# A change to a kernel

A Trainium2 kernel in Tile. Each change is traced through the code before it is run; then its result is given, and at the end why.

## The inputs

From the reference program:

~~~python
kernel_name = 'mk_gps_d4_gnn_r32_3acf6d'
~~~

The reference program's inputs, by name, type and shape:

~~~text
x: float32 [3125, 256]
src: int32 [50000]
dst: int32 [50000]
edge_weight: float32 [50000]
node_vec: float32 [3125]
L0_gnn_weight: float32 [256, 256]
L0_gnn_bias: float32 [256]
L0_mix_Wq: float32 [256, 256]
L0_mix_bq: float32 [256]
L0_mix_Wk: float32 [256, 256]
L0_mix_bk: float32 [256]
L0_mix_Wv: float32 [256, 256]
L0_mix_bv: float32 [256]
L0_mix_Wo: float32 [256, 256]
L0_mix_bo: float32 [256]
L0_mix_W1: float32 [256, 1024]
L0_mix_b1: float32 [1024]
L0_mix_W2: float32 [1024, 256]
L0_mix_b2: float32 [256]
L0_mix_ln1_g: float32 [256]
L0_mix_ln1_b: float32 [256]
L0_mix_ln2_g: float32 [256]
L0_mix_ln2_b: float32 [256]
L0_ffn_Wr: float32 [256, 8]
L0_ffn_br: float32 [8]
L0_ffn_W1: float32 [8, 256, 256]
L0_ffn_b1: float32 [8, 256]
L0_ffn_g1: float32 [8, 256]
L0_ffn_be1: float32 [8, 256]
L0_ffn_m1: float32 [8, 256]
L0_ffn_v1: float32 [8, 256]
L0_ffn_W2: float32 [8, 256, 256]
L0_ffn_b2: float32 [8, 256]
L0_ffn_g2: float32 [8, 256]
L0_ffn_be2: float32 [8, 256]
L0_ffn_m2: float32 [8, 256]
L0_ffn_v2: float32 [8, 256]
L0_ffn_Wo: float32 [8, 256, 256]
L0_ffn_bo: float32 [8, 256]
L1_gnn_W1: float32 [512, 256]
L1_gnn_a_src1: float32 [1, 4, 128]
L1_gnn_a_dst1: float32 [1, 4, 128]
L1_gnn_b1: float32 [512]
L1_gnn_W2: float32 [256, 512]
L1_gnn_a_src2: float32 [1, 1, 256]
L1_gnn_a_dst2: float32 [1, 1, 256]
L1_gnn_b2: float32 [256]
L1_mix_kln_weight: float32 [8, 1, 32]
L1_mix_kln_bias: float32 [8, 1, 32]
L1_mix_vln_weight: float32 [8, 1, 32]
L1_mix_vln_bias: float32 [8, 1, 32]
L1_ffn_Wr: float32 [256, 8]
L1_ffn_W1s: float32 [256, 1024]
L1_ffn_b1s: float32 [1024]
L1_ffn_W2s: float32 [1024, 256]
L1_ffn_b2s: float32 [256]
L1_ffn_W1p: float32 [8, 256, 1024]
L1_ffn_b1p: float32 [8, 1024]
L1_ffn_W2p: float32 [8, 1024, 256]
L1_ffn_b2p: float32 [8, 256]
L2_gnn_W1: float32 [256, 256]
L2_gnn_a_src1: float32 [4, 64]
L2_gnn_a_dst1: float32 [4, 64]
L2_gnn_b1: float32 [256]
L2_gnn_W2: float32 [256, 256]
L2_gnn_a_src2: float32 [1, 256]
L2_gnn_a_dst2: float32 [1, 256]
L2_gnn_b2: float32 [256]
L2_mix_t: float32 [4]
L2_mix_w_qkv: float32 [256, 384]
L2_mix_mem_kv: float32 [2, 4, 32, 4]
L2_mix_w_out: float32 [128, 256]
L2_mix_b_out: float32 [256]
L2_mix_g_out: float32 [256]
L2_mix_g_pre: float32 [256]
L2_ffn_attention_mask: float32 [8, 1, 1, 128]
L2_ffn_wr: float32 [256, 1]
L2_ffn_br: float32 [1]
L2_ffn_w1: float32 [256, 1024]
L2_ffn_b1: float32 [1024]
L2_ffn_w2: float32 [1024, 256]
L2_ffn_b2: float32 [256]
L3_gnn_gat_w: float32 [256, 256]
L3_gnn_gat_a_src: float32 [4, 64]
L3_gnn_gat_a_tgt: float32 [4, 64]
L3_gnn_gat_b: float32 [256]
L3_gnn_ln_local_g: float32 [256]
L3_gnn_ln_local_b: float32 [256]
L3_gnn_ln_global_g: float32 [256]
L3_gnn_ln_global_b: float32 [256]
L3_gnn_ln2_g: float32 [256]
L3_gnn_ln2_b: float32 [256]
L3_gnn_in_proj_w: float32 [512, 256]
L3_gnn_conv_w: float32 [256, 4]
L3_gnn_conv_b: float32 [256]
L3_gnn_x_proj_w: float32 [48, 256]
L3_gnn_dt_proj_w: float32 [256, 16]
L3_gnn_dt_proj_b: float32 [256]
L3_gnn_A_log: float32 [256, 16]
L3_gnn_D_param: float32 [256]
L3_gnn_out_proj_w: float32 [256, 256]
L3_gnn_wl: float32 [256, 256]
L3_gnn_wg: float32 [256, 256]
L3_gnn_ff1_w: float32 [512, 256]
L3_gnn_ff1_b: float32 [512]
L3_gnn_ff2_w: float32 [256, 512]
L3_gnn_ff2_b: float32 [256]
L3_mix_Wq: float32 [256, 256]
L3_mix_Wk: float32 [256, 256]
L3_mix_Wv: float32 [256, 256]
L3_mix_Wm: float32 [256, 256]
L3_mix_W1: float32 [512, 512]
L3_mix_W2: float32 [512, 256]
L3_mix_g1: float32 [256]
L3_mix_b1: float32 [256]
L3_mix_g2: float32 [256]
L3_mix_b2: float32 [256]
L3_ffn_gate_w: float32 [256, 8]
L3_ffn_gate_b: float32 [8]
L3_ffn_w1: float32 [8, 256, 1024]
L3_ffn_b1: float32 [8, 1024]
L3_ffn_w2: float32 [8, 1024, 256]
L3_ffn_b2: float32 [8, 256]
~~~

## The kernel

This version passes the check below. Parts that the changes do not touch are left out, as marked.

~~~python
from contextlib import ExitStack
from itertools import chain
import numpy as np
import concourse.bacc as bacc
import concourse.bass as bass
import concourse.tile as tile
from concourse import mybir
from concourse.bass_utils import run_bass_kernel_spmd
from concourse.masks import make_identity
F32 = mybir.dt.float32
BF16 = mybir.dt.bfloat16
I32 = mybir.dt.int32
AF = mybir.ActivationFunctionType
ALU = mybir.AluOpType
AX = mybir.AxisListType
PSUM = bass.MemoryType.PSUM
DRAM = bass.MemoryType.DRAM
N = 3125
D = 256
E = 50000
P = 125
NT = N // P
KC = D // 128
NG = 5
GB = NT // NG
GW = GB * P
EC = E // P
# ... lines 28 to 32 left out
SLOT = 128
# ... lines 34 to 47 left out
BLK = 2 * P
MAXB = (2 * N + 8 * (BLK - 1)) // BLK
OFTEN = 29
CAP = 489
GROUPS = [(g, min(4, NT - g)) for g in range(0, NT, 4)]
# ... lines 53 to 67 left out
class Net:
    def __init__(self, tc, ins):
        self.tc, self.nc, self.ins = tc, tc.nc, ins
# ... lines 71 to 76 stand in the diff
    def evac(self, out, in_):
        self.flip ^= 1
        if self.flip:
            self.nc.vector.tensor_copy(out, in_)
        else:
            self.nc.scalar.copy(out, in_)
    def weight(self, pool, name, tag=None, view=None):
        ap = self.ins[name] if view is None else view
        k, m = ap.shape
        t = pool.tile([128, k // 128, m], F32, name=tag or name)
        self.nc.sync.dma_start(t, ap.rearrange("(c p) m -> p c m", p=128))
        return t
    def rows(self, pool, name, parts=P, tag=None, view=None):
        ap = self.ins[name] if view is None else view
        m = ap.shape[-1]
        wide = 1 if parts == 1 else 128
        t = pool.tile([wide, m], F32, name=tag or name)
        self.nc.sync.dma_start(t, bass.AP(tensor=ap.tensor, offset=ap.offset, ap=[[0, wide], [1, m]]))
        return t[:parts]
    def parts(self, pool, name):
        nc = self.nc
        x = self.rows(pool, name, 3)
        part = pool.tile([3, x.shape[-1]], BF16, name=name + "_3")
        below = pool.tile([3, 2], F32, name=name + "_b")
        for k in range(2):
            nc.vector.tensor_scalar(below[:, k:k + 1], self.diff[:3, :1], -0.5 - k, None, op0=ALU.is_lt)
            nc.vector.tensor_copy(part, x)
            taken = pool.tile(list(part.shape), F32, name=name + "_t")
            nc.vector.tensor_scalar(taken, part, below[:, k:k + 1], None, op0=ALU.mult)
            nc.vector.tensor_sub(x, x, taken)
        nc.vector.tensor_copy(part, x)
        return part
# ... lines 109 to 115 left out
        shape = list(v.shape)
# ... lines 117 to 124 left out
    def norm_stats(self, pool, x, nt, eps, tag):
        nc = self.nc
        st = pool.tile([P, nt, 6], F32, name=f"{tag}_st")
        mv = pool.tile([P, nt, 2], F32, name=f"{tag}_mv")
        for i in range(nt):
            nc.vector.bn_stats(st[:, i, :], x[:, i, :])
            nc.vector.bn_aggr(mv[:, i, :], st[:, i, :])
        ve = pool.tile([P, nt], F32, name=f"{tag}_ve")
        nc.vector.tensor_scalar(ve, mv[:, :, 1], eps, None, op0=ALU.add)
        rs = pool.tile([P, nt], F32, name=f"{tag}_rs")
        self.rsqrt(pool, rs, ve, tag)
        return mv, rs
    def normed(self, pool, out, x, nt, eps, tag, g=None, b=None):
        nc = self.nc
        mv, rs = self.norm_stats(pool, x, nt, eps, tag)
# ... lines 140 to 145 left out
    def turn(self, psum, out, x, nt, chunks=KC, evac=None):
        for c in range(chunks):
            ps = psum.tile([128, 512], F32, name="ps_turn", tag="mm")
            for j in range(nt):
                self.nc.tensor.transpose(ps[:, j * P:(j + 1) * P], x[:, j, c * 128:(c + 1) * 128],
                                         self.ident[:P, :P])
            (evac or self.evac)(out[:, c, :], ps[:, :nt * P])
# ... lines 153 to 160 left out
    def product(self, ps, lhsT, rhs):
        n = len(lhsT)
        for k in range(n):
            self.nc.tensor.matmul(ps, lhsT[k], rhs[k], start=(k == 0), stop=(k == n - 1))
# ... lines 165 to 176 left out
        self.ident = c.tile([128, 128], F32, name="ident")
        make_identity(nc, self.ident)
        self.X = c.tile([P, NT, D], F32, name="X")
        self.halves(nc.scalar, self.X, self.ins["x"].rearrange("(i p) d -> p i d", p=P))
        self.ones = c.tile([1, 128], F32, name="ones")
# ... lines 182 to 198 left out
        self.listed = c.tile([1, 1], F32, name="listed")
# ... lines 200 to 206 left out
        shape = list(x.shape)
        whole = pool.tile(shape, I32, name=f"{tag}_i")
        nc.vector.tensor_scalar(whole, x, 1.0 / n, 0.25 / n, op0=ALU.mult, op1=ALU.add)
        part = pool.tile(shape, F32, name=f"{tag}_f")
# ... lines 211 to 216 left out
        nc.vector.scalar_tensor_tensor(r, low, float(n), rest, op0=ALU.mult, op1=ALU.add)
    def marks(self, out, values, first, op=ALU.is_equal):
        p, k, w, _ = out.shape
# ... lines 220 to 233 left out
        self.banks = self.sums.enter_context(self.pool("adj_bank", 3, PSUM))
# ... lines 235 to 240 left out
        count = tp.tile([128, 128], F32, name="count")
        nc.gpsimd.iota(count, pattern=[[1, 128]], base=0, channel_multiplier=0,
                       allow_small_or_imprecise_dtypes=True)
        self.count = count
# ... lines 245 to 259 left out
        ps = self.few.tile([128, 512], F32, name="few")
# ... lines 261 to 263 left out
            before = self.found2.tile([P, step // 2, TURNS + 1, 2], BF16, name="before")
# ... lines 265 to 276 left out
        later = tp.tile([NT, NT], F32, name="later")
        nc.vector.tensor_scalar(later, self.diff[:NT, :NT], 0.0, None, op0=ALU.is_gt)
        ps = self.few.tile([128, 512], F32, name="few")
# ... lines 280 to 314 left out
        shape = [P, SC, SLOT]
        held, code = (tp.tile(shape, F32, name=n) for n in ("held", "code"))
# ... lines 317 to 320 left out
        nc.vector.scalar_tensor_tensor(held, dest, 0.0, held, op0=ALU.is_ge, op1=ALU.mult)
        total = tp.tile([P, 1], F32, name="total")
# ... lines 323 to 337 left out
        ps = self.few.tile([128, 512], F32, name="few")
# ... lines 339 to 349 left out
                x = wp.tile([P, 4, D], F32, name="xn")
# ... lines 351 to 359 left out
        ps = self.few.tile([128, 512], F32, name="few")
# ... lines 361 to 393 left out
        shape = [128, LB, SLOT]
        held, dest = (tp.tile(shape, F32, name=n) for n in ("l_held", "l_dest"))
        total = tp.tile([128, 1], F32, name="l_total")
# ... lines 397 to 399 left out
        nc.vector.scalar_tensor_tensor(held, dest, 0.0, held, op0=ALU.is_ge, op1=ALU.mult)
        nc.vector.scalar_tensor_tensor(held, dest, P - 0.5, held, op0=ALU.is_lt, op1=ALU.mult,
                                       accum_out=total)
        nc.vector.scalar_tensor_tensor(dest, dest, 1.0, held, op0=ALU.add, op1=ALU.mult)
# ... lines 404 to 424 left out
        ps = self.few.tile([128, 512], F32, name="few")
# ... lines 426 to 432 left out
        steps = pool.tile([128, 128], BF16, name="steps")
        nc.gpsimd.iota(steps, pattern=[[1, 128]], base=0, channel_multiplier=0,
                       allow_small_or_imprecise_dtypes=True)
# ... lines 436 to 472 left out
        rows = self.adj_rows().rearrange("(h l) d -> l h d", l=P)
# ... lines 474 to 545 left out
            later = ap.tile([P, EC], F32, name="later")
# ... lines 547 to 582 left out
    def layer_input(self, pool=None, xn=None, xnt=None, pp=None):
        if pool is not None:
            xn = pool.tile([P, NT, D], F32, name="XN")
            xnt = pool.tile([128, KC, N], F32, name="XNT")
        with self.pool("li", 2) as wp, ExitStack() as es:
            pp = pp or es.enter_context(self.pool("li_ps", 4, PSUM))
            for g, n in GROUPS:
                self.normed(wp, xn[:, g:g + n, :], self.X[:, g:g + n, :], n, 1e-5, "li")
                self.turn(pp, xnt[:, :, g * P:(g + n) * P], xn[:, g:g + n, :], n)
        return xn, xnt
# ... lines 593 to 600 left out
    def outward(self, *args):
        self.through(self.outward_steps(*args))
    def hidden_steps(self, psum, out, w1, xt, chunks, func, bias=None, scale=None):
# ... lines 604 to 614 left out
    def outward_steps(self, psum, ht, w2, chunks, n, use, bias=None):
# ... lines 616 to 682 left out
    def attention_heads(self, qp, pp, qs, kvs, n):
        nc = self.nc
        o = qp.tile([P, 4, D], F32, name="heads")
        for j in range(n):
            ps = pp.tile([128, 512], F32, name="ps_heads", tag="mm")
            both = ps[:P, :KC * 132].rearrange("p (c f) -> p c f", c=KC)
            for c in range(KC):
                nc.tensor.matmul(both[:, c, :], qs[c][:, j * P:(j + 1) * P], kvs[:, c, :],
                                 start=True, stop=True)
            r = qp.tile([P, KC, 4], F32, name="r", bufs=2)
            nc.vector.tensor_scalar(r, both[:, :, 128:], 1e-6, None, op0=ALU.add)
            nc.vector.reciprocal(r, r)
            nc.vector.tensor_mul(o[:, j, :].rearrange("p (c h d) -> p c h d", c=KC, h=4),
# ... lines 696 to 720 stand in the diff
        b = pool.tile([8, D], F32, name=name)
        nc.sync.dma_start(b, self.ins[name])
        for i in tiles:
            ps = psum.tile([128, 512], F32, name="ps_wt", tag="mm")
            nc.tensor.transpose(ps[:8, :P], w[:, i, :], self.ident[:P, :P])
            wt = pool.tile([8, P], F32, name="wt", bufs=2)
            self.evac(wt, ps[:8, :P])
            ps = psum.tile([128, 512], F32, name="ps_eb", tag="mm")
# ... lines 729 to 731 left out
    def l0_mix(self, xnt):
        nc = self.nc
        with ExitStack() as es:
# ... lines 735 to 740 left out
            g1, c1, g2, c2 = (self.rows(wp, "L0_mix_" + k) for k in ("ln1_g", "ln1_b", "ln2_g", "ln2_b"))
# ... lines 742 to 744 left out
            bo, b2 = (self.parts(wp, "L0_mix_" + k) for k in ("bo", "b2"))
            ones = wp.tile([3, P], BF16, name="ones3")
# ... lines 747 to 772 left out
                    x = kp.tile([P, D], F32, name="xn")
# ... lines 774 to 778 left out
            def close(g, n, h, x1):
                def second(j, ps):
                    nc.vector.tensor_add(x1[:, j, :], ps, x1[:, j, :])
                yield from self.outward_steps(pp, h, w2, 8, n, second, (ones, b2))
                z = kp.tile([P, 4, D], F32, name="z", tag="norm")
                self.centred(kp, z[:, :n, :], x1[:, :n, :], n, "n2")
                z = z[:, :n, :]
                nc.gpsimd.tensor_mul(z, z, g2[:, None, :].to_broadcast([P, n, D]))
                nc.gpsimd.tensor_add(z, z, c2[:, None, :].to_broadcast([P, n, D]))
                nc.gpsimd.tensor_add(self.X[:, g:g + n, :], self.X[:, g:g + n, :], z)
# ... lines 789 to 817 left out
        pre = pool.tile([P, NT], F32, name="pre")
        self.nc.vector.tensor_scalar(pre, self.outdeg, 1.0, None, op0=ALU.max)
# ... lines 820 to 863 left out
    def l0_gnn(self, project, rest, xnt, tp):
        nc = self.nc
        with ExitStack() as es:
# ... lines 867 to 870 left out
            bias = self.rows(wp, "L0_gnn_bias")
            h = project()
            for g in range(NG):
                acc = [pp.tile([128, 512], F32, name=f"agg{b}") for b in range(GB)]
                beyond = kp.tile([P, GB, D + 1], F32, name="beyond", bufs=2)
                self.halves(nc.scalar, beyond, rest[g * GW:(g + 1) * GW, :].rearrange("(b p) d -> p b d", p=P))
                for s in range(NT):
# ... lines 878 to 880 left out
                    nc.scalar.copy(few, a)
                    for b in range(GB):
# ... lines 883 to 892 stand in the diff
                    self.rsqrt(kp, post, post, "post")
                    t = kp.tile([P, D], F32, name="t")
                    nc.vector.scalar_tensor_tensor(t, total[:, :D], post, bias,
                                                   op0=ALU.mult, op1=ALU.add)
                    nc.gpsimd.tensor_add(self.X[:, i, :], self.X[:, i, :], t)
                for b0, n in ((0, 3), (3, 2)):
                    i = g * GB + b0
                    x = kp.tile([P, 3, D], F32, name="xn", bufs=1)
                    self.centred(kp, x[:, :n, :], self.X[:, i:i + n, :], n, "li")
                    self.turn(tp, xnt[:, :, i * P:(i + n) * P], x[:, :n, :], n)
    def load_edges(self, out, matrix, s, g):
        self.halves(self.nc.sync, out, matrix[s * P:(s + 1) * P, g * GW:(g + 1) * GW])
    @staticmethod
    def halves(queue, out, in_):
        queue.dma_start(out[:EVEN], in_[:EVEN])
        queue.dma_start(out[EVEN:], in_[EVEN:])
    def l0_ffn(self, lp, xnt, arrive):
        nc = self.nc
        pre = "L0_ffn_"
        with ExitStack() as es:
            sp = es.enter_context(self.pool("f0"))
            wp = es.enter_context(self.pool("f0_w", 2))
            kp = es.enter_context(self.pool("f0_k", 2))
# ... lines 916 to 923 stand in the diff
                b, g, be, m, v = (self.cols(sp, pre + t + k) for t in ("b", "g", "be", "m", "v"))
                s = sp.tile(list(v.shape), F32, name="bn_s" + k)
# ... lines 926 to 931 left out
                scale.append(s)
                bias.append(b)
# ... lines 934 to 937 left out
            for turn in turns:
                for e in range(8):
# ... lines 940 to 943 left out
                    for g, n in turn:
# ... lines 945 to 949 left out
                        self.hidden(pp, h2[:, :, :w], w2, [h1[:, c, :w] for c in range(KC)],
                                    KC, AF.Relu, bias[1][:, ce], scale[1][:, ce])
                        def use(j, ps):
                            x = self.X[:, g + j, :]
                            nc.vector.scalar_tensor_tensor(x, ps, prob[:, g + j, e:e + 1], x,
                                                           op0=ALU.mult, op1=ALU.add)
                        self.outward(lp, h2, wo, KC, n, use)
                        if e == 1:
                            for _ in range(n):
                                next(more)
                    next(beside, None)
                    if e % 2:
# ... lines 962 to 967 stand in the diff
    def layer0(self):
        over = ExitStack()
        with self.under_way:
# ... lines 971 to 973 left out
            for k, _ in enumerate(self.l0_mix(self.xnt0)):
                if k in (6, 18):
                    next(lists, None)
                for _ in range(2 if k >= NT and k % 3 else 1):
                    next(fill, None)
            self.through(fill)
            self.filling.close()
            self.sums.close()
            lp = over.enter_context(self.pool("out_ps", 3, PSUM))
            project = lambda pool: self.l0_gnn_project(pool, self.xnt0, *scaled, lp)
            left = self.nc.values_load(self.left[0:1, 0:1], min_val=0, max_val=1)
            with self.tc.If(left > 0):
# ... lines 986 to 992 stand in the diff
        self.blank_rows()
        begun = self.begun = ExitStack()
        begun.push(turned)
        temporary = ExitStack()
        wp, kp, acc, gains = self.l1_mix_begin(begun, temporary)
        ends = GROUPS[-1][0], GROUPS[-2][0] + GROUPS[-2][1] - 1
        self.l0_ffn(lp, xnt, lambda pp, g, n: self.l1_arrive(pp, g, n, *ends, xnt, kp, acc, gains))
        temporary.close()
        over.close()
        self.begun_with = wp, acc, xnt
    def folded(self, pool, w, chunks, heads, names, out):
        nc = self.nc
        m = w.shape[-1]
        for k, name in enumerate(names):
            a = self.rows(pool, name, 128, tag=f"fold_a{k}")
            for c in range(chunks):
                t = pool.tile([128, m], F32, name="fold_t", bufs=2)
# ... lines 1010 to 1016 stand in the diff
        cells = heads * (width + 1)
        full = pool.tile([P, NT, cells + (heads if listed else 0)], F32, name=f"{tag}_h")
        h = full[:, :, :cells].rearrange("p i (h c) -> p i h c", h=heads)
# ... lines 1020 to 1028 stand in the diff
                self.product(ps[:P, :m], xs, [w[:, c, :] for c in range(KC)])
                nc.scalar.copy(h[:, i, :, :width], ps[:P, :m].rearrange("p (h c) -> p h c", h=heads))
# ... lines 1031 to 1036 stand in the diff
        with ExitStack() as es:
            mp = es.enter_context(self.pool("gm_m", 4))
            rp = es.enter_context(self.pool("gm_r", 2))
            pp = es.enter_context(self.pool("gm_ps", 4, PSUM))
            self.edge_max(mp, rp, pp, top, al, heads, loops)
        return top
    def edge_max(self, mp, rp, pp, top, al, heads, loops):
        nc = self.nc
        for g in range(NG):
            run = rp.tile([P, heads, GW], F32, name="run")
# ... lines 1047 to 1083 left out
    def gat_sum(self, h, al, c, heads, width, loops, use, spare=2):
        nc = self.nc
        per = min(512 // (width + 1), heads)
        banks = -(-GB * heads // per)
# ... lines 1088 to 1094 left out
            part = sp.tile([P, NT, 3, heads], F32, name="part")
# ... lines 1096 to 1100 left out
                rows = lp.tile([P, 2, heads, GW], F32, name="rows")
# ... lines 1102 to 1111 left out
                def parts(b):
                    return lambda hd: (acc(b, hd)[:, :width], acc(b, hd)[:, width:])
# ... lines 1114 to 1142 left out
    def gat_spans(self, pool, al, heads, listed=False):
# ... lines 1144 to 1163 left out
        nc.vector.tensor_reduce(most, wide, axis=AX.X, op=ALU.max)
# ... lines 1165 to 1169 left out
    def gat(self, h, al, heads, width, loops, use, eps=0.0):
# ... lines 1171 to 1187 left out
    def gat_factors(self, sp, far, al, heads, out=None):
# ... lines 1189 to 1191 left out
        pre = sp.tile([P, NT, heads], F32, name="gpre")
# ... lines 1193 to 1195 left out
        nc.scalar.activation(pre, over, AF.Exp, scale=0.2)
        nc.scalar.activation(over if out is None else out, over, AF.Exp, scale=0.8)
# ... lines 1198 to 1201 left out
        nc.scalar.activation(mine, mine, AF.Exp, scale=-0.8)
        return mine, over, pre
    def gat_lists(self, far, full, h, al, heads, width, loops, use, plan):
# ... lines 1205 to 1214 left out
        with ExitStack() as es:
# ... lines 1216 to 1305 left out
                rows = rp.tile([P, heads, w], F32, name="rows")
# ... lines 1307 to 1348 left out
                turned = mp.tile([128, most * SLOT], BF16, name="turned")
# ... lines 1350 to 1390 left out
            parts = sp.tile([P, NT, 3, heads], BF16, name="parts")
# ... lines 1392 to 1419 left out
            for k, (d, j0) in enumerate(batches):
# ... lines 1421 to 1442 left out
                w = kp.tile([SLOT, batch, heads], F32, name="weight")
# ... lines 1444 to 1460 left out
                if j0 + m == n:
                    if narrow:
# ... lines 1463 to 1470 left out
                        waiting.append(by_tile(x, 0, d, den))
# ... lines 1472 to 1482 left out
        banks = -(-GB * heads // per)
# ... lines 1484 to 1506 left out
            ahead = lp.tile([P, heads, GW], F32, name="rows")
# ... lines 1508 to 1515 left out
                def parts(b):
                    return lambda hd: (acc(b, hd)[:, :width], acc(b, hd)[:, width:])
# ... lines 1518 to 1538 left out
                        ahead = lp.tile([P, heads, GW], F32, name="rows")
# ... lines 1540 to 1555 left out
        pp = es.enter_context(self.pool("gf_ps", 2, PSUM))
# ... lines 1557 to 1579 left out
                rows.append(lp.tile([P, most], F32, name="rows"))
# ... lines 1581 to 1658 left out
    def outcome(steps):
        while True:
            try:
                next(steps)
            except StopIteration as end:
                return end.value
    @staticmethod
    def through(steps):
        for _ in steps or ():
            pass
    def elu(self, pool, x, tag, bufs=None):
# ... lines 1670 to 1673 left out
        nc.scalar.activation(m, m, AF.Copy, bias=-1.0)
        yield
        nc.vector.scalar_tensor_tensor(x, x, 0.0, m, op0=ALU.max, op1=ALU.add)
    def last_weights(self, pool, prefix, wide):
        chunks = wide // 128
        w2 = pool.tile([128, chunks, D + 2], F32, name="w2a")
        self.nc.sync.dma_start(w2[:, :, :D], self.ins[prefix + "W2"].rearrange("(c p) m -> p c m", p=128))
        b1 = self.rows(pool, prefix + "b1")
        with self.pool("tg_f") as fp:
            self.folded(fp, w2[:, :, :D], chunks, 1, [prefix + "a_src2", prefix + "a_dst2"], w2[:, :, D:])
        return w2, b1
# ... lines 1685 to 1737 left out
        self.nc.vector.scalar_tensor_tensor(out, acc, factor, self.heads32, op0=ALU.mult, op1=ALU.mult)
    def l1_mix_begin(self, es, temporary):
        pre = "L1_mix_"
        wp = es.enter_context(self.pool("m1_w", side="right"))
        kp = temporary.enter_context(self.pool("m1", 2, side="right"))
        cp = es.enter_context(self.pool("m1_acc", 1, PSUM, "right"))
        gains = [self.rows(wp, pre + k) for k in ("kln_weight", "kln_bias", "vln_weight", "vln_bias")]
        return wp, kp, cp.tile([128, KC, 256], F32, name="kv"), gains
    def l1_arrive(self, pp, g, n, first, last, xnt, kp, acc, gains):
        nc = self.nc
        kw, kb, vw, vb = gains
        X, out = self.X[:, g:g + n, :], kp.tile([P, 4, D], F32, name="xn")[:, :n, :]
# ... lines 1750 to 1756 left out
        mean, var, std = (kp.tile([P, 32], F32, name=k)[:, :m] for k in ("mean", "var", "std"))
        xc = kp.tile([P, 32, 32], F32, name="xc", bufs=1)[:, :m, :]
        sq = kp.tile([P, 32, 32], F32, name="sq", tag="k", bufs=1)[:, :m, :]
        nc.vector.tensor_reduce(mean, x, axis=AX.X, op=ALU.add)
# ... lines 1761 to 1764 left out
        nc.vector.tensor_reduce(var, sq, axis=AX.X, op=ALU.add)
        nc.vector.tensor_scalar(var, var, 1.0 / 31, 1e-30, op0=ALU.mult, op1=ALU.max)
        nc.scalar.activation(std, var, AF.Sqrt)
        nc.vector.reciprocal(mean, std)
        nc.vector.tensor_mul(mean, mean, var)
        nc.vector.tensor_add(std, std, mean)
# ... lines 1771 to 1776 left out
        v = kp.tile([P, 4, D], F32, name="v", bufs=1)
        for o, w, b in ((k, kw, kb), (v, vw, vb)):
# ... lines 1779 to 1784 stand in the diff
                nc.tensor.matmul(acc[:, c, :128], k[:, j, cs], v[:, j, cs],
                                 start=(g + j == first and c == 0), stop=(g + j == last),
                                 skip_group_check=True)
        yield
    def l1_mix_end(self, wp, acc, xnt):
        nc = self.nc
        with self.pool("m1_ps", 4, PSUM) as pp:
            kv = wp.tile([128, KC, 128], F32, name="kvn")
            for c in range(KC):
                self.head_mask_scaled(kv[:, c, :], acc[:, c, :128], 1.0 / N)
# ... lines 1795 to 1818 left out
    def l1_ffn(self, given):
        nc = self.nc
        pre = "L1_ffn_"
        with ExitStack() as es:
            sp = es.enter_context(self.pool("f1"))
            put = [sp.tile([P, NT], I32, name=f"put{k}") for k in range(2)]
            part = sp.tile([P, 2 * MAXB], F32, name="part")
            index = sp.tile([P, 2 * MAXB], I32, name="index")
# ... lines 1827 to 1831 left out
            with ExitStack() as es2:
# ... lines 1833 to 1874 left out
                for g, n in GROUPS:
# ... lines 1876 to 1879 left out
                    def use(j, ps):
# ... lines 1881 to 1884 left out
            gp = es.enter_context(self.pool("f1_g", 5))
# ... lines 1886 to 1899 left out
            def block(b, x, w1, w2, b1):
# ... lines 1901 to 1905 left out
                def keep(j, ps):
                    nc.scalar.activation(y[:, j, :], ps, AF.Copy, scale=part[:, 2 * b + j:2 * b + j + 1])
                    stores.append(self.scatter(out, index[:, 2 * b + j:2 * b + j + 1], y[:, j, :]))
                self.outward(pp, h, w2, 8, 2, keep)
# ... lines 1910 to 1916 left out
            total = nc.values_load(filled[0:1, 0:1], min_val=0, max_val=MAXB)
            with self.tc.If(total > OFTEN):
# ... lines 1919 to 1931 stand in the diff
        both = pool.tile([P, NT, 8], F32, name="both")
        nc.vector.tensor_scalar(first, rank, 0.0, None, op0=ALU.is_equal)
        nc.vector.tensor_scalar(both, rank, 2.0, None, op0=ALU.is_lt)
        nc.vector.tensor_mul(prob, prob, both)
        total = pool.tile([P, NT], F32, name="total")
        nc.vector.tensor_reduce(total, prob, axis=AX.X, op=ALU.add)
        nc.vector.reciprocal(total, total)
        nc.vector.tensor_mul(prob, prob, total[:, :, None].to_broadcast([P, NT, 8]))
# ... lines 1940 to 1952 left out
        steps = pool.tile([P, NT // 2 + 1], F32, name="steps")
# ... lines 1954 to 1959 left out
        count = pool.tile([P, 8], F32, name="blocks")
# ... lines 1961 to 1964 left out
        turns = pool.tile([P, MAXB], F32, name="turns")
# ... lines 1966 to 1990 left out
    def blank(self, rows, count, parts=8):
        nc = self.nc
        with self.pool("blank") as zp:
            width = count // 128
            zero = zp.tile([128, width // parts], F32, name="zero")
            nc.gpsimd.memset(zero, 0.0)
            zv = rows.rearrange("r d -> (r d)").rearrange("(b p f) -> b p f", b=parts, p=128)
            for b in range(parts):
                (nc.sync, nc.scalar)[b % 2].dma_start(zv[b], zero)
    def blank_rows(self):
        self.rows1 = self.dram.tile([MAXB * BLK, D + 4], F32, name="f1_rows")
        self.out1 = self.dram.tile([2 * N + MAXB * BLK, D], F32, name="f1_out")
        self.blank(self.rows1, MAXB * BLK * (D + 4), 10)
    def layer1(self):
        wp, acc, xnt = self.begun_with
        pre = "L1_gnn_"
# ... lines 2007 to 2033 stand in the diff
            cp = es.enter_context(self.pool("m2_acc", 1, PSUM))
            wqkv = self.weight(wp, pre + "w_qkv")
# ... lines 2036 to 2042 stand in the diff
            for c in range(KC):
                nc.vector.tensor_scalar(wqkv[:, c, :], wqkv[:, c, :], gp[:, c:c + 1], None, op0=ALU.mult)
# ... lines 2045 to 2054 stand in the diff
                    i = g + j
                    ps = pp.tile([128, 512], F32, name="ps_qkv", tag="mm")
                    self.product(ps[:P, :384], [xnt[:, c, i * P:(i + 1) * P] for c in range(KC)],
                                 [wqkv[:, c, :] for c in range(KC)])
# ... lines 2059 to 2068 stand in the diff
                nc.scalar.activation(q[:, :n], q[:, :n], AF.Exp)
                nc.vector.tensor_reduce(m[:, :n], q[:, :n], axis=AX.X, op=ALU.add)
# ... lines 2071 to 2081 stand in the diff
            ps = pp.tile([128, 512], F32, name="ps_kr", tag="mm")
            nc.tensor.transpose(ps[:, :128], km[:, 0:1].to_broadcast([128, 128]), self.ident)
# ... lines 2084 to 2087 left out
            for t in range(2):
                ps = pp.tile([128, 512], F32, name="ps_mem", tag="mm")
                nc.tensor.transpose(ps[:4, :128], mem[:, t, :], self.ident)
# ... lines 2091 to 2093 left out
            nc.scalar.activation(mk, mk, AF.Exp)
            acc = cp.tile([128, 512], F32, name="ctx")
            nc.tensor.matmul(acc[:, :129], mk, mt[:, 1, :], start=True, stop=False)
            for g, n in GROUPS:
                kg = k[:, g:g + n, :]
                nc.vector.tensor_sub(kg, kg, kr[:P, None, :].to_broadcast([P, n, 128]))
                nc.scalar.activation(kg, kg, AF.Exp)
                for j in range(n):
                    nc.tensor.matmul(acc[:, :129], k[:, g + j, :], v[:, g + j, :],
                                     start=False, stop=(g + j == NT - 1))
# ... lines 2104 to 2126 stand in the diff
        self.spread(psum, [(row[:, g:g + n, :], [key[:, g + j:g + j + 1] for j in range(n)])
                           for g, n in GROUPS])
        count = pool.tile([P, NT, 3], F32, name="place_n")
        ones = pool.tile([P, P], F32, name="place_1")
        nc.vector.memset(count, 0.0)
        nc.gpsimd.memset(ones, 1.0)
        equal = ALU.is_ge if before == ALU.is_gt else ALU.is_le
        for i in range(NT):
# ... lines 2135 to 2137 left out
            def tally(o, x, op, w, slot):
                nc.vector.scalar_tensor_tensor(o, x, k, w, op0=op, op1=ALU.mult,
                                               accum_out=count[:, i, slot:slot + 1])
# ... lines 2141 to 2145 left out
    def l2_ffn(self, given):
        nc = self.nc
        pre = "L2_ffn_"
        with ExitStack() as es:
            sp = es.enter_context(self.pool("f2"))
            xn = sp.tile([P, NT, D], F32, name="XN")
# ... lines 2152 to 2157 left out
            wr = self.weight(sp, pre + "wr")
            b1 = self.cols(sp, pre + "b1")
            b2 = self.rows(sp, pre + "b2")
            br = self.rows(sp, pre + "br")
# ... lines 2162 to 2174 left out
            for g, n in GROUPS:
# ... lines 2176 to 2179 left out
                def use(j, ps):
# ... lines 2181 to 2185 left out
                self.outward(pp, h, w2, 8, n, use)
    def layer2(self):
        pre = "L2_gnn_"
        with self.pool("g2_h2") as low:
            last = self.last_terms(low)
# ... lines 2191 to 2198 stand in the diff
    def centred(self, pool, out, x, n, tag):
        nc = self.nc
        mv, rs = self.norm_stats(pool, x, n, 1e-5, tag)
        mean = pool.tile([P, n], F32, name=f"{tag}_mr")
        nc.vector.scalar_tensor_tensor(mean, mv[:, :, 0], -1.0, rs, op0=ALU.mult, op1=ALU.mult)
        for i in range(n):
            nc.scalar.activation(out[:, i, :], x[:, i, :], AF.Identity, bias=mean[:, i:i + 1],
                                 scale=rs[:, i:i + 1])
    def l3_mix_weights(self, wp):
        pre = "L3_mix_"
        return ([self.weight(wp, pre + k) for k in ("Wq", "Wm", "W1", "W2")]
                + [self.cols(wp, pre + k) for k in ("g1", "b1")] + [self.rows(wp, pre + "g2")])
    def l3_mix(self, weights, kvs, pp, xt):
        nc = self.nc
        wq, wm, w1, w2, g1, c1, g2 = weights
# ... lines 2214 to 2310 left out
    def l3_mamba(self, xs, ys, beside):
        nc = self.nc
        pre = "L3_gnn_"
        S = 16
# ... lines 2315 to 2536 left out
    def peak(self, keep, pool, pk, al, heads):
        nc = self.nc
        far, near = self.gat_spans(keep, al, heads, True)
        K = PEAKS
# ... lines 2541 to 2926 left out
~~~

## The check

Each version is built for the chip and then run in the instruction-level simulator with its race detector on. The run must end, and the outputs must be finite and agree with the reference within bounds. A version can fail by a data race, a semaphore race, a deadlock, NaN or inf, wrong values, a read of memory that it has not written, or a refusal by the build. The simulator fills memory that was never written with NaN and refuses most reads of bytes that still belong to an earlier tile. Tile gives a tile its slot at its first write; tiles of one tag take their slots in the order in which the code first writes them, while other ready work may be reordered; a deadlock over slots is found when the kernel is built.

## Change 1, to the kernel above

~~~diff
--- before.py
+++ after.py
@@ -71,6 +71,8 @@
         self.flip = 0
     def pool(self, name, bufs=1, space=None, side=None):
         kw = {} if space is None else {"space": space}
+        if space != DRAM:
+            kw["reuse_waits"] = "tile"
         if side is not None:
             kw["side"] = side
         return self.tc.tile_pool(name=name, bufs=bufs, **kw)
@@ -696,25 +698,27 @@
                                  both[:, :, :128].rearrange("p c (h d) -> p c h d", h=4),
                                  r[:, :, :, None].to_broadcast([P, KC, 4, 32]))
         return o
-    def probabilities(self, pool, psum, xnt, wr, br=None):
-        nc = self.nc
-        p = pool.tile([P, NT, 8], F32, name="prob")
+    def probabilities(self, pool, psum, xnt, wr, br=None, p=None, g=0, n=NT):
+        nc = self.nc
+        if p is None:
+            p = pool.tile([P, NT, 8], F32, name="prob")
         ps = psum.tile([128, 512], F32, name="ps_router", tag="mm")
-        for i in range(NT):
-            self.product(ps[:P, i * 8:(i + 1) * 8], [xnt[:, c, i * P:(i + 1) * P] for c in range(KC)],
+        for i in range(n):
+            self.product(ps[:P, i * 8:(i + 1) * 8], [xnt[:, c, (g + i) * P:(g + i + 1) * P] for c in range(KC)],
                          [wr[:, c, :] for c in range(KC)])
-        logits = ps[:P, :NT * 8].rearrange("p (i e) -> p i e", e=8)
+        logits = ps[:P, :n * 8].rearrange("p (i e) -> p i e", e=8)
+        part = p[:, g:g + n, :]
         if br is None:
-            nc.vector.tensor_copy(p, logits)
+            nc.vector.tensor_copy(part, logits)
         else:
-            nc.vector.tensor_add(p, logits, br[:, None, :].to_broadcast([P, NT, 8]))
-        m = pool.tile([P, NT], F32, name="prob_m")
-        nc.vector.tensor_reduce(m, p, axis=AX.X, op=ALU.max)
-        nc.vector.tensor_sub(p, p, m[:, :, None].to_broadcast([P, NT, 8]))
-        nc.scalar.activation(p, p, AF.Exp)
-        nc.vector.tensor_reduce(m, p, axis=AX.X, op=ALU.add)
+            nc.vector.tensor_add(part, logits, br[:, None, :].to_broadcast([P, n, 8]))
+        m = pool.tile([P, n], F32, name="prob_m")
+        nc.vector.tensor_reduce(m, part, axis=AX.X, op=ALU.max)
+        nc.vector.tensor_sub(part, part, m[:, :, None].to_broadcast([P, n, 8]))
+        nc.scalar.activation(part, part, AF.Exp)
+        nc.vector.tensor_reduce(m, part, axis=AX.X, op=ALU.add)
         nc.vector.reciprocal(m, m)
-        nc.vector.tensor_mul(p, p, m[:, :, None].to_broadcast([P, NT, 8]))
+        nc.vector.tensor_mul(part, part, m[:, :, None].to_broadcast([P, n, 8]))
         return p
     def expert_bias(self, pool, psum, w, name, tiles):
         nc = self.nc
@@ -883,10 +887,12 @@
                         for k in range(3):
                             nc.tensor.matmul(acc[b][:P, :D + 1], few[:, b * P:(b + 1) * P], h[k][:, s, :],
                                              start=(s == 0 and k == 0), stop=(s == NT - 1 and k == 2))
+                totals = kp.tile([P, GB, D + 1], F32, name="total", bufs=1)
+                for b in range(GB):
+                    nc.vector.tensor_add(totals[:, b, :], acc[b][:P, :D + 1], beyond[:, b, :])
                 for b in range(GB):
                     i = g * GB + b
-                    total = kp.tile([P, D + 1], F32, name="total")
-                    nc.vector.tensor_add(total, acc[b][:P, :D + 1], beyond[:, b, :])
+                    total = totals[:, b, :]
                     post = kp.tile([P, 1], F32, name="post")
                     nc.vector.tensor_scalar(self.entered[:, i:i + 1], total[:, D:], 0.5, None, op0=ALU.is_gt)
                     nc.vector.tensor_scalar(post, total[:, D:], 1.0, None, op0=ALU.max)
@@ -916,8 +922,12 @@
             pp = es.enter_context(self.pool("f0_ps", 4, PSUM))
             wr = self.weight(sp, pre + "Wr")
             br = self.rows(sp, pre + "br")
-            prob = self.probabilities(sp, pp, xnt, wr, br)
-            turns = [[GROUPS[-1], GROUPS[0]]] + [[group] for group in GROUPS[1:-1]]
+            prob = sp.tile([P, NT, 8], F32, name="prob")
+            turns = [[GROUPS[0]], [GROUPS[-1], GROUPS[1]]] + [[group] for group in GROUPS[2:-1]]
+            def route(turn):
+                for g, n in turn:
+                    self.probabilities(kp, pp, xnt, wr, br, prob, g, n)
+            route(turns[0])
             more = self.expert_bias(sp, pp, prob, pre + "bo", [g + j for turn in turns for g, n in turn for j in range(n)])
             scale, bias = [], []
             for k in ("1", "2"):
@@ -962,6 +972,8 @@
                         d = next(tiles, None)
                         if d is not None:
                             self.edge_marks(mk, d, *needs)
+                    if e == 5 and turn is not turns[-1]:
+                        route(turns[turns.index(turn) + 1])
                 self.through(beside)
                 beside = chain.from_iterable(arrive(pp, g, n) for g, n in turn)
             self.through(beside)
@@ -986,7 +998,12 @@
                 self.any_adjacency()
                 with self.pool("g0_r") as hp:
                     self.l0_rest(project(hp), self.rest)
+            ready = self.ready = ExitStack()
+            rp = ready.enter_context(self.pool("g1_w", side="right"))
+            weights = self.last_weights(rp, "L1_gnn_", 512)
             turned = ExitStack()
+            gp = turned.enter_context(self.pool("g1_p", side="right"))
+            self.ready_with = weights, self.project_weights(gp, "L1_gnn_", "W1", 4, ("a_src1", "a_dst1"))
             xnt = turned.enter_context(self.pool("in0f", side="right")).tile([128, KC, N], F32, name="XNT")
             with self.pool("g0_h") as hp:
                 self.l0_gnn(lambda: project(hp), self.rest, xnt, lp)
@@ -1010,7 +1027,15 @@
                 nc.vector.tensor_mul(t, w[:, c, :], a)
                 nc.vector.tensor_reduce(out[:, c, k * heads:(k + 1) * heads],
                                         t.rearrange("p (h c) -> p h c", h=heads), axis=AX.X, op=ALU.add)
-    def gat_project(self, pool, xnt, prefix, wname, heads, names, tag, listed=False):
+    def gat_project(self, *args):
+        return self.outcome(self.project_steps(*args))
+    def project_weights(self, pool, prefix, wname, heads, names):
+        w = self.weight(pool, prefix + wname)
+        wa = pool.tile([128, KC, 2 * heads], F32, name="wa")
+        with self.pool("gp_f") as fp:
+            self.folded(fp, w, KC, heads, [prefix + k for k in names], wa)
+        return w, wa
+    def project_steps(self, pool, xnt, prefix, wname, heads, names, tag, listed=False, weights=None):
         nc = self.nc
         m = self.ins[prefix + wname].shape[-1]
         width = m // heads
@@ -1020,9 +1045,8 @@
         al = pool.tile([P, NT, 2 * heads], F32, name=f"{tag}_al")
         nc.gpsimd.memset(h[:, :, :, width:width + 1], 1.0)
         with self.pool("gp") as wp, self.pool("gp_ps", 3, PSUM) as pp:
-            w = self.weight(wp, prefix + wname)
-            wa = wp.tile([128, KC, 2 * heads], F32, name="wa")
-            self.folded(wp, w, KC, heads, [prefix + k for k in names], wa)
+            w, wa = weights or self.project_weights(wp, prefix, wname, heads, names)
+            yield
             for i in range(NT):
                 xs = [xnt[:, c, i * P:(i + 1) * P] for c in range(KC)]
                 ps = pp.tile([128, 512], F32, name="ps_h", tag="mm")
@@ -1031,6 +1055,7 @@
                 ps = pp.tile([128, 512], F32, name="ps_al", tag="mm")
                 self.product(ps[:P, :2 * heads], xs, [wa[:, c, :] for c in range(KC)])
                 nc.scalar.copy(al[:, i, :], ps[:P, :2 * heads])
+                yield
         return (full, h) if listed else h, al
     def gat_max(self, pool, al, heads, loops):
         top = pool.tile([P, NT, heads], F32, name="top")
@@ -1779,6 +1804,7 @@
             nc.vector.tensor_mul(o[:, :n, :], y, w[:, None, :].to_broadcast([P, n, D]))
             nc.gpsimd.tensor_add(o[:, :n, :], o[:, :n, :], b[:, None, :].to_broadcast([P, n, D]))
         yield
+        yield
         for j in range(n):
             for c in range(KC):
                 cs = slice(c * 128, (c + 1) * 128)
@@ -1919,13 +1945,16 @@
                 for b in range(OFTEN, MAXB):
                     block(b, *load(b))
             self.apart(stores, "rows of all pairs differ")
-            for i in range(NT):
-                y = gp.tile([P, 2, D], F32, name="yg")
-                self.halves((nc.sync, nc.scalar)[i % 2], y,
-                            out[:2 * N, :].rearrange("(k i p) d -> i p k d", k=2, p=P)[i])
-                x = self.X[:, i, :]
-                for k in range(2):
-                    nc.vector.tensor_add(x, x, y[:, k, :])
+    def l1_routed(self, pool, g, n):
+        nc = self.nc
+        for b in range(g, g + n, 2):
+            m = min(2, g + n - b)
+            y = pool.tile([P, 2, 2, D], F32, name="yg", tag="rows", bufs=3)
+            for j in range(m):
+                self.halves((nc.sync, nc.scalar)[j % 2], y[:, j],
+                            self.out1[:2 * N, :].rearrange("(k i p) d -> i p k d", k=2, p=P)[b + j])
+            nc.gpsimd.tensor_add(y[:, :m, 0, :], y[:, :m, 0, :], y[:, :m, 1, :])
+            nc.vector.tensor_add(self.X[:, b:b + m, :], self.X[:, b:b + m, :], y[:, :m, 0, :])
     def l1_route(self, pool, psum, prob, rank, put, ends, number, owner, filled):
         nc = self.nc
         first = pool.tile([P, NT, 8], F32, name="first")
@@ -2007,27 +2036,25 @@
         with self.pool("g1_h2") as low:
             last = self.last_terms(low)
             with self.pool("g1_h") as hp:
-                weights = self.last_weights(hp, pre, 512)
-                h, al = self.gat_project(hp, xnt, pre, "W1", 4, ("a_src1", "a_dst1"), "g1", True)
+                weights, projection = self.ready_with
+                h, al = self.gat_project(hp, xnt, pre, "W1", 4, ("a_src1", "a_dst1"), "g1", True, projection)
                 self.l1_mix_end(wp, acc, xnt)
                 self.begun.close()
                 self.gat_heads(weights, h, al, *last, 4, 128, False, 1e-16)
+            self.ready.close()
             self.l1_ffn(lambda xn, xnt: self.gat_last(pre, *last, False, 1e-16, xn, xnt))
-    def row_norm(self, pool, x, n, tag):
-        nc = self.nc
-        ss = pool.tile([P, n], F32, name=f"{tag}_ss")
-        sq = pool.tile([P, 4, D], F32, name="rn_sq", bufs=1)
-        r = pool.tile([P, n], F32, name=f"{tag}_r16")
-        for j in range(n):
-            nc.scalar.activation(sq[:, j, :], x[:, j, :], AF.Square, accum_out=ss[:, j:j + 1])
-        nc.vector.tensor_scalar(ss, ss, 1e-24, None, op0=ALU.max)
+    def row_scale(self, pool, ss, tag):
+        nc = self.nc
+        r = pool.tile(list(ss.shape), F32, name=f"{tag}_r16")
         self.rsqrt(pool, r, ss, tag)
         nc.vector.tensor_scalar(r, r, float(D) ** 0.5, None, op0=ALU.mult)
         return r
-    def l2_mix(self, xn, xnt, between):
+    def l2_mix(self, ip, project):
         nc = self.nc
         pre = "L2_mix_"
         with ExitStack() as es:
+            xn = ip.tile([P, NT, D], F32, name="XN")
+            xnt = ip.tile([128, KC, N], F32, name="XNT")
             wp = es.enter_context(self.pool("m2_w"))
             kp = es.enter_context(self.pool("m2", 2))
             pp = es.enter_context(self.pool("m2_ps", 4, PSUM))
@@ -2036,7 +2063,9 @@
             wout = wp.tile([128, D], F32, name="wout")
             nc.sync.dma_start(wout, self.ins[pre + "w_out"])
             gp = self.cols(wp, pre + "g_pre")
-            bo = self.rows(wp, pre + "b_out")
+            bo = self.parts(wp, pre + "b_out")
+            ones = wp.tile([3, P], BF16, name="ones3")
+            nc.vector.memset(ones, 1.0)
             go = self.rows(wp, pre + "g_out")
             mem = wp.tile([128, 2, 4], F32, name="mem")
             nc.sync.dma_start(mem, self.ins[pre + "mem_kv"].rearrange("k h d m -> (h d) k m"))
@@ -2045,10 +2074,26 @@
             k = wp.tile([P, NT, 128], F32, name="k")
             v = wp.tile([P, NT, 129], F32, name="v")
             qt = wp.tile([128, N], F32, name="qt")
-            kmax = wp.tile([P, 128], F32, name="kmax")
+            kmax = wp.tile([P, 4, 128], F32, name="kmax")
             nc.gpsimd.memset(v[:, :, 128:], 1.0)
-            for g, n in GROUPS:
-                r = self.row_norm(kp, xn[:, g:g + n, :], n, "pre")
+            def arrive(g, n):
+                self.l1_routed(kp, g, n)
+                x, out = self.X[:, g:g + n, :], xn[:, g:g + n, :]
+                mv, rs = self.norm_stats(kp, x, n, 1e-5, "li")
+                mean = kp.tile([P, n], F32, name="li_mr")
+                nc.vector.scalar_tensor_tensor(mean, mv[:, :, 0], -1.0, rs, op0=ALU.mult, op1=ALU.mult)
+                for j in range(n):
+                    nc.scalar.activation(out[:, j, :], x[:, j, :], AF.Identity, bias=mean[:, j:j + 1],
+                                         scale=rs[:, j:j + 1])
+                ss = kp.tile([P, n], F32, name="pre_ss")
+                nc.vector.tensor_mul(ss, rs, rs)
+                nc.vector.tensor_mul(ss, ss, mv[:, :, 1])
+                nc.vector.tensor_scalar(ss, ss, float(D), 1e-24, op0=ALU.mult, op1=ALU.max)
+                r = self.row_scale(kp, ss, "pre")
+                nc.gpsimd.tensor_add(x, x, out)
+                self.turn(pp, xnt[:, :, g * P:(g + n) * P], out, n)
+                return r
+            def keys(g, n, r):
                 q = kp.tile([P, 4, 4, 32], F32, name="q")
                 qv = q.rearrange("p i h d -> p i (h d)")
                 for j in range(n):
@@ -2059,10 +2104,10 @@
                     nc.scalar.activation(qv[:, j, :], ps[:P, :128], AF.Copy, scale=r[:, j:j + 1])
                     nc.vector.tensor_scalar(k[:, i, :], ps[:P, 128:256], r[:, j:j + 1], None, op0=ALU.mult)
                     nc.scalar.activation(v[:, i, :128], ps[:P, 256:384], AF.Copy, scale=r[:, j:j + 1])
-                    if i == 0:
-                        nc.vector.tensor_copy(kmax, k[:, i, :])
-                    else:
-                        nc.vector.tensor_max(kmax, kmax, k[:, i, :])
+                if g == 0:
+                    nc.gpsimd.tensor_copy(kmax, k[:, :4, :])
+                else:
+                    nc.vector.tensor_max(kmax[:, :n], kmax[:, :n], k[:, g:g + n, :])
                 m = kp.tile([P, 4, 4], F32, name="qm")
                 nc.vector.tensor_reduce(m[:, :n], q[:, :n], axis=AX.X, op=ALU.max)
                 nc.vector.tensor_sub(q[:, :n], q[:, :n], m[:, :n, :, None].to_broadcast([P, n, 4, 32]))
@@ -2071,11 +2116,34 @@
                 nc.vector.reciprocal(m[:, :n], m[:, :n])
                 nc.vector.tensor_scalar(m[:, :n], m[:, :n], 32 ** -0.5, None, op0=ALU.mult)
                 nc.vector.tensor_mul(q[:, :n], q[:, :n], m[:, :n, :, None].to_broadcast([P, n, 4, 32]))
+                return qv
+            steps = project(xnt)
+            held = None
+            result = []
+            def projected(count):
+                for _ in range(count):
+                    try:
+                        next(steps)
+                    except StopIteration as end:
+                        result.append(end.value)
+            def turned(g, n, qv):
                 self.turn(pp, qt[:, None, g * P:(g + n) * P], qv, n, 1)
-            h = between()
+            r = arrive(*GROUPS[0])
+            projected(1)
+            for i, (g, n) in enumerate(GROUPS):
+                later = arrive(*GROUPS[i + 1]) if i + 1 < len(GROUPS) else None
+                qv = keys(g, n, r)
+                if held:
+                    turned(*held)
+                held, r = (g, n, qv), later
+                projected(n)
+            turned(*held)
+            projected(1)
             km = wp.tile([128, 2], F32, name="km")
+            nc.vector.tensor_max(kmax[:, :2], kmax[:, :2], kmax[:, 2:])
+            nc.vector.tensor_max(kmax[:, 0], kmax[:, 0], kmax[:, 1])
             ps = pp.tile([128, 512], F32, name="ps_km", tag="mm")
-            nc.tensor.transpose(ps[:, :P], kmax, self.ident[:P, :P])
+            nc.tensor.transpose(ps[:, :P], kmax[:, 0], self.ident[:P, :P])
             nc.vector.tensor_reduce(km[:, 0:1], ps[:, :P], axis=AX.X, op=ALU.max)
             nc.vector.tensor_reduce(km[:, 1:2], mem[:, 0, :], axis=AX.X, op=ALU.max)
             nc.vector.tensor_max(km[:, 0:1], km[:, 0:1], km[:, 1:2])
@@ -2104,23 +2172,30 @@
             ctx = wp.tile([128, 128], F32, name="ctxn")
             nc.vector.reciprocal(km[:, 1:2], acc[:, 128:129])
             self.head_mask_scaled(ctx, acc[:, :128], km[:, 1:2])
-            nc.gpsimd.tensor_add(self.X, self.X, xn)
+            ps = pp.tile([128, 512], F32, name="ps_ctx", tag="mm")
+            nc.tensor.transpose(ps[:, :128], ctx, self.ident)
+            ctxt = wp.tile([128, 128], F32, name="ctxt")
+            nc.vector.tensor_copy(ctxt, ps[:, :128])
+            ps = pp.tile([128, 512], F32, name="ps_both", tag="mm")
+            nc.tensor.matmul(ps[:, :D], ctxt, wout, start=True, stop=True)
+            both = wp.tile([128, D], F32, name="both")
+            nc.vector.tensor_copy(both, ps[:, :D])
             for g, n in GROUPS:
-                w = n * P
-                ps = pp.tile([128, 512], F32, name="ps_o", tag="mm")
-                nc.tensor.matmul(ps[:, :w], ctx, qt[:, g * P:g * P + w], start=True, stop=True)
-                o = kp.tile([128, 4 * P], F32, name="o")
-                nc.scalar.copy(o[:, :w], ps[:, :w])
-                y = kp.tile([P, 4, D], F32, name="y")
+                y = kp.tile([P, 4, D], F32, name="y", tag="rows", bufs=3)
+                ss = kp.tile([P, n], F32, name="post_ss")
+                sq = kp.tile([P, D], F32, name="post_sq", bufs=1)
+                banks = []
                 def use(j, ps):
-                    nc.vector.tensor_add(y[:, j, :], ps, bo)
-                self.outward(pp, o[:, None, :], wout[:, None, :], 1, n, use)
-                r = self.row_norm(kp, y[:, :n, :], n, "post")
+                    banks.append(ps)
+                    nc.scalar.activation(sq, ps, AF.Square, accum_out=ss[:, j:j + 1])
+                self.outward(pp, qt[:, None, g * P:(g + n) * P], both[:, None, :], 1, n, use, (ones, bo))
+                nc.vector.tensor_scalar(ss, ss, 1e-24, None, op0=ALU.max)
+                r = self.row_scale(kp, ss, "post")
                 for j in range(n):
-                    nc.vector.scalar_tensor_tensor(y[:, j, :], y[:, j, :], r[:, j:j + 1], go,
+                    nc.vector.scalar_tensor_tensor(y[:, j, :], banks[j], r[:, j:j + 1], go,
                                                    op0=ALU.mult, op1=ALU.mult)
                 nc.gpsimd.tensor_add(self.X[:, g:g + n, :], self.X[:, g:g + n, :], y[:, :n, :])
-        return h
+        return result[0]
     def places(self, pool, psum, rank, key, before):
         nc = self.nc
         row = pool.tile([P, NT, P], F32, name="place_row")
@@ -2191,8 +2266,7 @@
             with self.pool("g2_h") as hp:
                 weights = self.last_weights(hp, pre, 256)
                 with self.pool("in2") as ip:
-                    xn, xnt = self.layer_input(ip)
-                    h, al = self.l2_mix(xn, xnt, lambda: self.gat_project(
+                    h, al = self.l2_mix(ip, lambda xnt: self.project_steps(
                         hp, xnt, pre, "W1", 4, ("a_src1", "a_dst1"), "g2", True))
                 self.gat_heads(weights, h, al, *last, 4, 64, True, 0.0)
             self.l2_ffn(lambda xn, xnt: self.gat_last(pre, *last, True, 0.0, xn, xnt))
~~~

### Trace

1. Hunks in order.
 - `pool`: adds `reuse_waits="tile"` to every pool that is not DRAM.
 - `probabilities`: works on `p[:, g:g+n, :]`, one "mm" bank per call.
 - `l0_gnn`: one `totals` tile [125,5,257], filled from the five `acc` banks.
 - `l0_ffn`: routing per turn, and `turns` reordered.
 - `layer0`: `g1_w` and `g1_p` pools on the right, with the L1 weights loaded early.
 - `project_steps`: `gat_project` becomes a generator that may take ready weights.
 - `l1_arrive`: a second `yield`.
 - `l1_routed`: the sum of pair rows moves from `l1_ffn` to layer 2.
 - `layer1`: uses `ready_with`, closes `ready`.
 - `l2_mix`: `arrive`/`keys`/`turned` pipeline, `kmax` [125,4,128], folded `both`, banks held for the norm, bias through `parts`.

2. `reuse_waits` and space. What the pool argument does is not printed, so nothing rests on it. The early weights add w2a 4·258·4 = 4128 bytes, b1 about 2 KiB, W1 4096, wa 64, and `totals` takes 5140 per partition. The total around `l0_ffn` cannot be formed from the printed lines.

3. `probabilities`: for (g,n) = (24,1), columns 0..7 of the bank hold tile 24, read from `xnt[:, c, 3000:3125]`. `part` is p[:, 24:25, :]. `prob_m` is [125,1] from `kp`. Writer and readers name the same rows, and the shapes agree.

4. `l0_gnn`: does any `acc` bank get read late? All five adds precede the rest, each after its own stop matmul. `total = totals[:, b, :]` is [125,257], so `total[:, D:]` is still [125,1]. `totals` has one slot; group g+1's first add waits for group g's readers, which do not depend on it. Closed.

5. `l0_ffn` turns by hand. NT = 25 gives GROUPS (0,4),(4,4),(8,4),(12,4),(16,4),(20,4),(24,1). Old turns: [(24,1),(0,4)], then (4,4) to (20,4). New turns: [(0,4)], [(24,1),(4,4)], (8,4), (12,4), (16,4), (20,4). Is each `prob` slice written before use? Turn 0 is routed before the loop; turn t+1 at `e == 5` of turn t, before its e = 0. `more` walks the tiles in the same new order, n per group at `e == 1`, so it too reads routed tiles. Does routing read an `xnt` slice that `arrive` has overwritten? `arrive` of a group follows that group's own turn, so no.

6. Who else depends on the order of turns? `beside = chain.from_iterable(arrive(pp, g, n) for g, n in turn)` makes arrivals follow the turns. The first arrivals, run beside turn 1, are now tiles 0,1,2,3; those beside turn 2 are tile 24 and then 4..7; the last is 20..23. `arrive` passes `*ends`, and `ends = GROUPS[-1][0], GROUPS[-2][0] + GROUPS[-2][1] - 1` is untouched by the diff: first = 24, last = 20+4−1 = 23.

7. The accumulation: `start=(g + j == first and c == 0)`, into `acc[:, c, :128]` of one bank ([128,2,256] F32 = 2048 bytes).
 - Old order: tile 24 arrives first, its c = 0 matmul starts and clears the bank's bits, and c = 1 overwrites because its bits are clear. All 25 tiles add up.
 - New order: tiles 0..3 run with start False for both c, onto whatever bits and data the bank had.
 - Then tile 24, c = 0, runs with start True. The Trainium skill's PSUM page states that such a matmul clears the written bits of the whole 2 KiB bank over the quadrants it writes, and overwrites its own elements. Columns 0..127 therefore hold tile 24 alone. Its c = 1 matmul finds clear bits in columns 256..383 and overwrites there too.
 - Tiles 4..23 then add. The stop falls on tile 23, still last.

8. Could scheduling put tile 24 first? All these matmuls write one accumulator tile on TensorE in code order, with write dependences on the same bytes, so tiles 0..3 stay before tile 24. `skip_group_check=True` silences the group check. The final sum holds 21 of 25 tiles; tiles 0..3, 500 of 3125 nodes, are lost. `l1_mix_end` then scales by 1.0/N over the full N, so kv is wrong by a sizeable share while finite. Any stale content tiles 0..3 added onto is overwritten as well, so no NaN survives through it.

9. Could the failure show as a stale read instead? The early matmuls without start may add to bits left set by an earlier tenant of the bank. Which bits were set is not printed, and a matmul is issued as a write of the tile. This remains a smaller possibility than wrong values.

10. The second `yield` in `l1_arrive` only shifts pacing; `self.through(beside)` drains what is left. The right-side pools nest g1_w, g1_p, in0f, m1_w, m1, and close in reverse: `temporary`, then `begun` (m1_w, then `turned`), then `ready` after `gat_heads` has used the weights. Closed.

11. `project_steps` counts: one yield after the weights, 25 for tiles. `projected(1)`, sum of n = 25, then `projected(1)` meets StopIteration and stores the value. Group i is projected after `arrive(i)` has written its `xnt`. PSUM: 4 + 1 + 3 = 8 banks. Closed.

12. `l2_mix` rotation: `r` has two slots and two live values; `q` two slots, held one turn later, released by `turned`. `l1_routed` writes y[:, 0] only when m = 1 and reads only that. `kmax` is filled by group 0 in all four rows; the last group touches row 0 only. The sum of squares D·var·rs² equals that of the normalised row. Closed.

13. Output: `both` = ctxtᵀ·wout = ctx·wout, so qtᵀ·both is the former product. Two banks are held for n = 4 in a pool of four; the squares of all four tiles need only those, and the multiplies release them for the next group. Whether `self.diff` still lives for `parts` is in a left-out line.

14. Weighing: the lost tiles of step 7 occur on every schedule, and the loss is finite. A refusal for space or a stale PSUM read is only possible. The forecast is finite but wrong values, through the kv accumulator of the layer 1 mix restarted at tile 24.

Verdict before the run: it gives wrong values (chance of passing: 4 in 100).

### Result

The version read memory that it had not written, or went out of bounds.

~~~text
RuntimeError: Attempt to read data for psum tensor kv_14333 (id: 504) accessed memory that's potentially conflicting with
  - ps_hidden_5055 (line 608, 
~~~

## Trying a fix

Steps 6, 7 and 9 found it: the reordered `turns` deliver tile 0 first while `ends` keeps first = 24. The message, cut after line 608, names `kv_14333` (id 504) adding where `ps_hidden_5055` still owns the bytes. `ends` must name tile 0; 23 stays last.

~~~diff
--- before.py
+++ after.py
@@ -1013,5 +1013,5 @@
         temporary = ExitStack()
         wp, kp, acc, gains = self.l1_mix_begin(begun, temporary)
-        ends = GROUPS[-1][0], GROUPS[-2][0] + GROUPS[-2][1] - 1
+        ends = GROUPS[0][0], GROUPS[-2][0] + GROUPS[-2][1] - 1
         self.l0_ffn(lp, xnt, lambda pp, g, n: self.l1_arrive(pp, g, n, *ends, xnt, kp, acc, gains))
         temporary.close()
~~~

Tile 0 at c = 0 now starts the bank, c = 1 overwrites on clear bits, and tiles 1..3, 24 and 4..23 add, with the stop on 23. No instruction or byte is added, so space stays the same. The risk is a second fault that this one hid in `l1_routed` or the `l2_mix` pipeline, which the run may not have reached. The printed lines there agree, which favours a pass. Chance of passing: 85 in 100.

The patched version passed the check.

The run confirms that with `first` = 0 the whole check passes, the layer 2 pipeline included; the patched version was not run on a chip. The patch cures the fault: tile 0 now carries the start and tile 23 still the stop. It gives up no overlap and no part of the change. The other hunks passed together and were not tested one by one. The printed code shows no second place to mend.

## Why change 1 failed

The first matmul issued into the `kv` bank must carry the start, since nothing zeroes the bank in the printed code; the first `c = 1` matmul relies on the bits that this start clears. A matmul without the start adds to the old data where the written bit is set; the Trainium skill's PSUM page states this. Before the change the old `turns` put `GROUPS[-1]` first, so the tile that `ends` names came first. That the check counts such an add as a read is inferred from the message and the repair.

A chip would be harmed: tile 24's start would clear the whole bank's bits, and tiles 0 to 3 would be lost from the sum (not run).

The trace in hindsight. Steps 6 and 7 found the defect itself. The forecast went wrong in step 9, which demoted the stale read because "Which bits were set is not printed", and in step 14, which called it "only possible".

The bits did not have to be printed: a bank that an earlier tile's matmuls wrote has them set on the columns written, unless a later start, or a later transpose of 1- or 2-byte elements, cleared them. `cp.tile([128, KC, 256], F32, name="kv")` is a fresh tile with no earlier writer in the printed code, and its first write is an accumulating matmul. Such a read comes before any output is compared, so it had to rank above wrong values. Step 9's remark that the matmul "is issued as a write of the tile" left out the read that accumulation performs.

The loss of 4 of the 25 tiles in step 8 follows from the code, but the run stopped before any output was compared. The patched version does not have it, since its first arrival carries the start.

To carry over. When a change reorders the producers of a PSUM accumulation, check that the flag naming the first matmul moved with the order. If it did not, and nothing else started or zeroed the bank for this tile, rank the read of an unstarted bank ahead of the wrong sum.
